# A change to a kernel

A Trainium2 kernel in Tile for eight cores. Each change is traced through the code before it is run; then its result is given, and at the end why.

## The inputs

From the reference program:

~~~python
kernel_name = 'mk_adj_resnorm_d1_adj_r2_447996'
_drawn_inputs = setup_float32
def setup_float32(seed: int=0):
    np.random.seed(seed)
    _w = jnp.asarray
    def _rec_inputs():
        import jax
        import jax.numpy as jnp
        _gk = jax.random.key(0)
        x = -0.0001538 + 1 * jax.random.normal(jax.random.fold_in(_gk, 1), (32, 256, 384), jnp.float32)
        _a = jax.random.bernoulli(jax.random.fold_in(_gk, 2), 0.03125, (32, 256, 256))
        _a = jnp.logical_or(_a, jnp.swapaxes(_a, -1, -2))
        _a = jnp.logical_or(_a, jnp.eye(256, dtype=bool))
        _af = _a.astype(jnp.float32)
        _af = _af * jax.random.uniform(jax.random.fold_in(_gk, 3), (32, 256, 256), jnp.float32, 0.05, 4.42607)
        adj = _af
        return (x, adj)
    x, adj = _rec_inputs()
    def _L0_gnn_setup():
        import jax, jax.numpy as jnp
        import numpy as np
        NUM_HEADS = 12
        HIDDEN = 384
        HEAD = HIDDEN // NUM_HEADS
        SCALE = HIDDEN ** (-0.5)
        key = jax.random.key(0)
        ks = jax.random.split(key, 8)
        B, N = (16, 256)
        std = HIDDEN ** (-0.5)
        return {'x': jax.random.normal(ks[0], (B, N, HIDDEN), dtype=jnp.float32), 'encoding_bias': jax.random.normal(ks[1], (B, N, N), dtype=jnp.float32), 'Wq': jax.random.normal(ks[2], (HIDDEN, HIDDEN), dtype=jnp.float32) * std, 'Wk': jax.random.normal(ks[3], (HIDDEN, HIDDEN), dtype=jnp.float32) * std, 'Wv': jax.random.normal(ks[4], (HIDDEN, HIDDEN), dtype=jnp.float32) * std, 'bv': jax.random.normal(ks[5], (HIDDEN,), dtype=jnp.float32) * 0.01, 'Wo': jax.random.normal(ks[6], (HIDDEN, HIDDEN), dtype=jnp.float32) * std, 'bo': jax.random.normal(ks[7], (HIDDEN,), dtype=jnp.float32) * 0.01}
    _L0_gnn_all = _L0_gnn_setup()
    _L0_gnn_in = {k: v for k, v in _L0_gnn_all.items() if k in ('Wq', 'Wk', 'Wv', 'bv', 'Wo', 'bo')}
    del _L0_gnn_all
    return {'x': x, 'adj': adj, 'L0_gnn_Wq': _L0_gnn_in['Wq'], 'L0_gnn_Wk': _L0_gnn_in['Wk'], 'L0_gnn_Wv': _L0_gnn_in['Wv'], 'L0_gnn_bv': _L0_gnn_in['bv'], 'L0_gnn_Wo': _L0_gnn_in['Wo'], 'L0_gnn_bo': _L0_gnn_in['bo']}
def setup_float32(seed=0):
    import zlib
    import numpy as np
    out = dict(_drawn_inputs(seed))
    spreads = {}
    factors = {'L0_gnn_bv': 5.199, 'L0_gnn_bo': 5.737}
    for name, (base, spread) in spreads.items():
        noise = np.random.default_rng([zlib.crc32(name.encode()), seed]).standard_normal(out[name].shape)
        drawn = base * np.exp(spread * noise) if base else spread * noise
        out[name] = jnp.asarray(drawn.astype(out[name].dtype))
    for name, factor in factors.items():
        out[name] = (out[name] * factor).astype(out[name].dtype)
    return out
def setup_inputs():
    return {k: jnp.asarray(v).astype(jnp.bfloat16) for k, v in setup_float32(0).items()}
~~~

## The kernel

This version passes the check below.

~~~python
import concourse.bass as bass
from concourse import mybir
from concourse.libnrt import (
    PhysicalAddress,
    get_dma_mask_from_physical,
    logical_to_physical_core_id,
)
from concourse.masks import make_identity
BF16 = mybir.dt.bfloat16
F32 = mybir.dt.float32
ALU = mybir.AluOpType
AF = mybir.ActivationFunctionType
ENG = mybir.EngineType
N_CORES = 8
B, N, H = 32, 256, 384
WARM = 5
HEADS, HD = 12, 32
VW = HD + 2
WS = H // N_CORES
E_HI, R_LO, R_HI = 1e13, 1e-30, 1e15
BPC = B // N_CORES
SCALE = H ** -0.5
EPS = 1e-5
def input_shard_spec():
    rows = (("core_a", "core_b", "hbm"), None)
    return {"L0_gnn_Wv": rows, "L0_gnn_Wo": rows}
def bcast(ap, shape):
    return ap.broadcast_to(shape)
def kernel(tc, ins, outs):
    nc = tc.nc
    x, adj, out = ins["x"], ins["adj"], outs[0]
    w_in = {k: ins["L0_gnn_W" + k] for k in "qkvo"}
    with (
        tc.sbuf_pool(name="const", bufs=1) as const,
        tc.sbuf_pool(name="work", bufs=3) as work,
        tc.sbuf_pool(name="small", bufs=4) as small,
        tc.psum_pool(name="ps_s", bufs=1) as ps_s,
        tc.psum_pool(name="ps_o", bufs=1) as ps_o,
        tc.psum_pool(name="ps_m", bufs=3) as ps_m,
    ):
        ident = const.tile([128, 128], BF16, name="ident")
        make_identity(nc, ident[:])
        zero = const.tile([128, 512], BF16, name="zero")
        nc.vector.memset(zero[:], 0.0)
        mhalf = const.tile([128, 2], F32, name="mhalf")
        nc.gpsimd.memset(mhalf[:], -0.5)
        xa = const.tile([128, BPC, 2, H], BF16, name="xa")
        xs = [xa[:, b] for b in range(BPC)]
        xb = [const.tile([128, 2, H], BF16, name=f"xb{b}") for b in range(BPC)]
        adja = const.tile([128, BPC, 2, N], BF16, name="adja")
        adjs = [adja[:, b] for b in range(BPC)]
        recs = const.tile([128, BPC * 3, 8, 2], F32, name="recs")
        esum = const.tile([128, 2 * BPC], F32, name="esum")
        ajunk = const.tile([128, 2 * N], BF16, name="ajunk")
        okall = const.tile([128, N_CORES], F32, name="okall")
        okme = okall[:, 0:1]
        ones = const.tile([128, 1], F32, name="ones")
        nc.gpsimd.memset(okall[:], 1.0)
        nc.gpsimd.memset(ones[:], 1.0)
        wa = {k: const.tile([128, 3, H], BF16, name=f"w{k}") for k in "qk"}
        wsh = const.tile([WS, 2, H], BF16, name="wsh")
        wmine = const.tile([128, 2, 3, WS], BF16, name="wmine")
        wvo = const.tile([128, N_CORES, 2, 3, WS], BF16, name="wvo")
        bvb = const.tile([128, H], BF16, name="bvb")
        bob = const.tile([128, H], BF16, name="bob")
        def load_w(eng, k, lo, hi):
            eng.dma_start(
                out=wa[k][:, lo:hi], in_=w_in[k][lo * 128 : hi * 128, :].rearrange("(o p) i -> p o i", p=128)
            )
        def load_x(eng, rank, lo, hi):
            eng.dma_start(
                out=xa[:, lo:hi],
                in_=x[rank * BPC + lo : rank * BPC + hi].rearrange("b (p t) h -> p b (t h)", t=2),
            )
        def load_adj(eng, rank, lo, hi):
            eng.dma_start(
                out=adja[:, lo:hi],
                in_=adj[rank * BPC + lo : rank * BPC + hi].rearrange("b (p t) m -> p b (t m)", t=2),
            )
        nc.gpsimd.dma_start(out=bvb[:], in_=ins["L0_gnn_bv"][:].unsqueeze(0).broadcast_to([128, H]))
        nc.gpsimd.dma_start(out=bob[:], in_=ins["L0_gnn_bo"][:].unsqueeze(0).broadcast_to([128, H]))
        for arm in tc.SwitchCoreId([ENG.SP, ENG.Activation], n=128):
            rank = arm.logical % 8
            load_x(nc.sync, rank, 0, 1)
            load_w(nc.scalar, "q", 0, 1)
            load_w(nc.sync, "k", 0, 1)
            for i, k in enumerate("vo"):
                nc.sync.dma_start(out=wsh[:, i], in_=w_in[k][:, :])
            load_adj(nc.scalar, rank, 0, 1)
            load_w(nc.sync, "q", 1, 3)
            load_w(nc.sync, "k", 1, 3)
            load_x(nc.sync, rank, 1, 2)
            load_adj(nc.sync, rank, 1, 2)
            load_x(nc.sync, rank, 2, BPC)
            load_adj(nc.sync, rank, 2, BPC)
        v1 = [const.tile([128, 2, HEADS, VW], BF16, name=f"v1{b}") for b in range(BPC)]
        for b in range(BPC):
            nc.gpsimd.memset(v1[b][:, 0, :, HD:VW], 1.0)
            nc.gpsimd.memset(v1[b][:, 1, :, HD : HD + 1], 1.0)
            nc.gpsimd.memset(v1[b][:, 1, :, HD + 1 : VW], 0.0)
        xT = [const.tile([128, 3, N], BF16, name=f"xT{b}") for b in range(BPC)]
        wT = const.tile([128, 2, 3, H], BF16, name="wT")
        E = [const.tile([128, 2 * N], BF16, name=f"E{b}") for b in range(BPC)]
        qk = {(b, g): const.tile([128, 2, N], BF16, name=f"qk{b}{g}") for b in range(BPC) for g in range(3)}
        rounds = [(b, [t]) for b in range(BPC) for t in range(2)]
        every = [const.tile([128, N_CORES, len(ts) * H], BF16, name=f"every{r}") for r, (b, ts) in enumerate(rounds)]
        wslot = {k: i for i, k in enumerate("qk")}
        def transpose_w(parts):
            pt = ps_m.tile([128, len(parts), 3, 128], BF16, name="pm")
            for i, (k, o) in enumerate(parts):
                for ic in range(3):
                    nc.tensor.transpose(pt[:, i, ic, :], wa[k][:, o, ic * 128 : (ic + 1) * 128], ident[:])
            def evacuate(copies):
                for i, (k, o) in enumerate(parts):
                    copies[i % len(copies)](out=wT[:, wslot[k], :, o * 128 : (o + 1) * 128], in_=pt[:, i])
            return evacuate
        def transpose_shards():
            pt = ps_m.tile([128, 2, 3, WS], BF16, name="pm")
            for i in range(2):
                for ic in range(3):
                    nc.tensor.transpose(
                        pt[:, i, ic, :], wsh[:, i, ic * 128 : (ic + 1) * 128], ident[0:WS, 0:WS]
                    )
            return lambda copy: copy(out=wmine[:], in_=pt[:])
        def gather_shards(cc):
            sem = cc.sems[len(rounds) + 1]
            inc = cc.remote_dma_broadcast_einops(
                wvo[:].rearrange("p r i c o -> p r (i c o)"),
                wmine[:].rearrange("p i c o -> p (i c o)"),
                remote_sem=sem,
                repeat="R p f -> S p R f",
            )
            cc.wait_inc(sem, inc, acquire=[wvo[:]])
        def transpose_x(b):
            pt = ps_m.tile([128, 3, N], BF16, name="pm")
            for ic in range(3):
                for t in range(2):
                    nc.tensor.transpose(
                        pt[:, ic, t * 128 : (t + 1) * 128], xs[b][:, t, ic * 128 : (ic + 1) * 128], ident[:]
                    )
            return lambda copy: copy(out=xT[b][:], in_=pt[:])
        def adj_exp(b):
            pt = ps_m.tile([128, 2, 2, 128], BF16, name="pm")
            for s in range(2):
                for t in range(2):
                    nc.tensor.transpose(
                        pt[:, s, t, :],
                        adjs[b][:, t, :].rearrange("p (m s) -> p s m", s=2)[:, s, :],
                        ident[:],
                    )
            return lambda: nc.scalar.activation(
                out=E[b][:],
                in_=pt[:].rearrange("p a b c -> p (a b c)"),
                func=AF.Exp,
                accum_out=esum[:, b : b + 1],
            )
        def project_qk(b, g):
            pq = ps_m.tile([128, 2, N], F32, name="pm")
            for i in range(2):
                for ic in range(3):
                    nc.tensor.matmul(
                        pq[:, i, :],
                        lhsT=wT[:, i, ic, g * 128 : (g + 1) * 128],
                        rhs=xT[b][:, ic, :],
                        start=ic == 0,
                        stop=ic == 2,
                    )
            return lambda copy: copy(out=qk[b, g][:], in_=pq[:])
        def project_v(b, s):
            pv = ps_m.tile([128, H], F32, name="pm")
            for ic in range(3):
                nc.tensor.matmul(
                    pv[:],
                    lhsT=xT[b][:, ic, s * 128 : (s + 1) * 128],
                    rhs=wvo[:, :, 0, ic, :],
                    start=ic == 0,
                    stop=ic == 2,
                )
            return lambda: nc.vector.tensor_tensor(
                out=v1[b][:, s, :, 0:HD],
                in0=pv[:].rearrange("p (h d) -> p h d", d=HD),
                in1=bvb[:].rearrange("p (h d) -> p h d", d=HD),
                op=ALU.add,
            )
        def scores(b, g):
            ss = [ps_s.tile([128, 2, 2, N], F32, name=f"s_ps{hp}") for hp in range(2)]
            for s in range(2):
                for j in range(4):
                    r = slice(32 * j, 32 * j + 32)
                    nc.tensor.matmul(
                        ss[j // 2][:, j % 2, s, :],
                        lhsT=qk[b, g][r, 1, s * 128 : (s + 1) * 128],
                        rhs=qk[b, g][r, 0, :],
                        start=True,
                        stop=True,
                        tile_position=(32 * j, 0),
                    )
            return ss
        def new_pair(name):
            return [work.tile([128, 2, 2, N], BF16, name=name, bufs=6) for _ in range(2)]
        def exponent(ss, p_sb, hp, n):
            nc.scalar.activation(
                out=p_sb[hp][:].rearrange("p a b c -> p (a b) c")[:, :, n],
                in_=ss[hp][:].rearrange("p a b c -> p (a b) c")[:, :, n],
                func=AF.Exp,
                scale=SCALE,
            )
        def weigh(b, p_sb, p_w, hp, n, eng=nc.vector):
            weights = E[b][:].rearrange("p (b c) -> p b c", b=2)[:, :, n].unsqueeze(1)
            eng.tensor_tensor(
                out=p_w[hp][:, :, :, n],
                in0=p_sb[hp][:, :, :, n],
                in1=weights.broadcast_to([128, 2, 2, n.stop - n.start]),
                op=ALU.mult,
            )
        def attend(b, g, pws, ts, bank=None):
            if bank is None:
                bank = ps_o.tile([128, 512], F32, name="po")[:]
            po = bank[:, 0 : 8 * VW].rearrange("p (a b) -> p a b", b=VW)
            for j in range(4):
                for t in ts:
                    for s in range(2):
                        nc.tensor.matmul(
                            po[:, t * 4 + j, :],
                            lhsT=pws[j // 2][:, j % 2, s, t * 128 : (t + 1) * 128],
                            rhs=v1[b][:, s, g * 4 + j, :],
                            start=s == 0,
                            stop=s == 1,
                        )
            on = work.tile([128, 8, HD], BF16, name="on", bufs=3)
            r = slice(4 * ts[0], 4 * ts[-1] + 4)
            rec = recs[:, b * 3 + g, r]
            nc.vector.reciprocal(out=rec, in_=po[:, r, HD:VW])
            def normalize():
                nc.vector.tensor_tensor(
                    out=on[:, r],
                    in0=po[:, r, 0:HD],
                    in1=rec[:, :, 0:1].broadcast_to([128, 4 * len(ts), HD]),
                    op=ALU.mult,
                )
            return bank, on, normalize
        def transpose_o(b, g, bank, on, ts):
            pt = bank[:, 384:512].bitcast(BF16).rearrange("p (t n) -> p t n", t=2)
            for t in ts:
                nc.tensor.transpose(pt[:, t, :], on[:, 4 * t : 4 * t + 4, :].rearrange("p h d -> p (h d)"), ident[:])
            tt = slice(ts[0], ts[-1] + 1)
            return lambda copy: copy(out=oTs[b][:, tt, g, :], in_=pt[:, tt])
        def project_out(b, t, py, parts):
            for c in parts:
                if c < 0:
                    nc.tensor.matmul(py[:], lhsT=ident[:], rhs=xb[b][:, t, :], start=True, stop=False)
                else:
                    nc.tensor.matmul(
                        py[:], lhsT=oTs[b][:, t, c, :], rhs=wvo[:, :, 1, c, :], start=False, stop=c == 2
                    )
        def new_bank():
            return ps_m.tile([128, 512], F32, name="pm")[:]
        def new_out():
            return ps_m.tile([128, H], F32, name="pm")
        def statistics(py):
            st = small.tile([128, 6], F32, name="st")
            nc.vector.bn_stats(out=st[:], in_=py[:])
            return st
        def moments(st, shift=False):
            mv = small.tile([128, 2], F32, name="mv")
            nc.vector.bn_aggr(out=mv[:], in_=st[:])
            veps = small.tile([128, 1], F32, name="veps")
            rstd = small.tile([128, 1], F32, name="rstd")
            nc.gpsimd.tensor_scalar(veps[:], mv[:, 1:2], EPS, None, ALU.add)
            nc.gpsimd.tensor_tensor(out=rstd[:], in0=veps[:], in1=mhalf[:, 0:1], op=ALU.pow)
            if not shift:
                return mv, rstd
            nmr = small.tile([128, 1], F32, name="nmr")
            nc.gpsimd.tensor_scalar(nmr[:], mv[:, 0:1], rstd[:], -1.0, ALU.mult, ALU.mult)
            return mv, rstd, nmr
        def copy_out(py):
            ysb = work.tile([128, H], F32, name="ysb", bufs=4)
            nc.scalar.copy(out=ysb[:], in_=py[:])
            return ysb
        def layer_norm(st, ysb, res, t):
            mv, rstd = moments(st)
            nc.gpsimd.tensor_scalar(res[:, t, :], ysb[:], mv[:, 0:1], rstd[:], ALU.subtract, ALU.mult)
        for b in range(BPC):
            nc.gpsimd.tensor_tensor(
                out=xb[b][:], in0=xs[b][:], in1=bob[:].unsqueeze(1).broadcast_to([128, 2, H]), op=ALU.add
            )
        ress = [const.tile([128, 2, H], BF16, name=f"res{b}") for b in range(BPC)]
        oTs = [const.tile([128, 2, 3, 128], BF16, name=f"oT{b}") for b in range(BPC)]
        def exchange(cc, sem):
            b, ts = rounds[sem]
            cols = slice(ts[0] * H, (ts[-1] + 1) * H)
            tt = slice(ts[0], ts[-1] + 1)
            nc.sync.dma_start(out=out[b].rearrange("(p t) h -> p t h", t=2)[:, tt, :], in_=ress[b][:, tt, :])
            for arm in tc.SwitchCoreId([ENG.Pool, ENG.SP], n=128):
                rank = arm.logical % 8
                dst = logical_to_physical_core_id(arm.logical - rank, arm.node_id_4, trn_type="TRN2")
                if rank:
                    pa = PhysicalAddress.from_phys(dst)
                    cc.remote_dma(
                        every[sem][:, rank, :],
                        ress[b][:].rearrange("p t h -> p (t h)")[:, cols],
                        remote_sem=cc.sems[sem],
                        pid=pa.pnc,
                        routing_id=pa.rid,
                        dma_engine_mask=get_dma_mask_from_physical(arm.pa.phys, dst),
                    )
                else:
                    cc.wait_entry_barrier(synchronizes=[every[sem][:]])
                    inc = 0
                    for r in range(1, 8):
                        peer = logical_to_physical_core_id(arm.logical + r, arm.node_id_4, trn_type="TRN2")
                        inc += bin(get_dma_mask_from_physical(peer, dst)).count("1")
                    cc.wait_inc(cc.sems[sem], inc, acquire=[every[sem][:]])
                    nc.sync.dma_start(
                        out=out[:, :, :].rearrange("(r b) (p t) h -> p r b (t h)", b=BPC, t=2)[:, 1:, b, cols],
                        in_=every[sem][:, 1:, :],
                    )
        def check_adj(b):
            nc.scalar.activation(
                out=ajunk[:],
                in_=adjs[b].rearrange("p t m -> p (t m)"),
                func=AF.Exp,
                scale=-1.0,
                accum_out=esum[:, BPC + b : BPC + b + 1],
            )
        def check_rows():
            r, rh = (recs[:, :, :, i] for i in range(2))
            shape = [128, BPC * 3, 8]
            ge, ok, half, pad = (small.tile(shape, F32, name=n, bufs=1) for n in ("ge", "ok", "half", "pad"))
            okr = small.tile([128, 1], F32, name="okr", bufs=1)
            etop = small.tile([128, 1], F32, name="etop", bufs=1)
            nc.vector.tensor_scalar(ge[:], r, R_LO, None, ALU.is_ge)
            nc.vector.tensor_scalar(half[:], rh, 1.0 / 128, None, ALU.is_equal)
            nc.vector.scalar_tensor_tensor(ok[:], r, R_HI, ge[:], ALU.is_le, ALU.mult)
            nc.vector.scalar_tensor_tensor(pad[:], r, 1.0 / 256, half[:], ALU.is_equal, ALU.mult)
            nc.vector.tensor_reduce(out=etop[:], in_=esum[:], axis=mybir.AxisListType.X, op=ALU.max)
            nc.vector.tensor_tensor(out=ok[:], in0=ok[:], in1=pad[:], op=ALU.subtract)
            nc.vector.tensor_reduce(out=okr[:], in_=ok[:], axis=mybir.AxisListType.XY, op=ALU.min)
            nc.vector.scalar_tensor_tensor(okme, etop[:], E_HI, okr[:], ALU.is_le, ALU.mult)
        def exchange_ok(cc):
            for arm in tc.SwitchCoreId([ENG.Pool], n=128):
                rank = arm.logical % 8
                dst = logical_to_physical_core_id(arm.logical - rank, arm.node_id_4, trn_type="TRN2")
                if rank:
                    pa = PhysicalAddress.from_phys(dst)
                    cc.remote_dma(
                        okall[:, rank : rank + 1],
                        okme,
                        remote_sem=cc.sems[len(rounds)],
                        pid=pa.pnc,
                        routing_id=pa.rid,
                        dma_engine_mask=get_dma_mask_from_physical(arm.pa.phys, dst),
                    )
                else:
                    inc = 0
                    for r in range(1, 8):
                        peer = logical_to_physical_core_id(arm.logical + r, arm.node_id_4, trn_type="TRN2")
                        inc += bin(get_dma_mask_from_physical(peer, dst)).count("1")
                    cc.wait_inc(cc.sems[len(rounds)], inc, acquire=[okall[:]])
        def recompute(i):
            xi = work.tile([128, 2, H], BF16, name="f_x", bufs=1)
            ai = work.tile([128, 2, N], BF16, name="f_a", bufs=1)
            nc.sync.dma_start(out=xi[:], in_=x[bass.ds(i, 1)].rearrange("o (p t) h -> p (o t) h", t=2))
            nc.sync.dma_start(out=ai[:], in_=adj[bass.ds(i, 1)].rearrange("o (p t) m -> p (o t) m", t=2))
            xbi = work.tile([128, 2, H], BF16, name="f_xb", bufs=1)
            nc.gpsimd.tensor_tensor(
                out=xbi[:], in0=xi[:], in1=bob[:].unsqueeze(1).broadcast_to([128, 2, H]), op=ALU.add
            )
            xTi = work.tile([128, 3, N], BF16, name="f_xT", bufs=1)
            pt = ps_m.tile([128, 3, N], BF16, name="pm")
            for ic in range(3):
                for t in range(2):
                    nc.tensor.transpose(
                        pt[:, ic, t * 128 : (t + 1) * 128], xi[:, t, ic * 128 : (ic + 1) * 128], ident[:]
                    )
            nc.vector.tensor_copy(out=xTi[:], in_=pt[:])
            qki = work.tile([128, 3, 2, N], BF16, name="f_qk", bufs=1)
            for g in range(3):
                pq = ps_m.tile([128, 2, N], F32, name="pm")
                for w in range(2):
                    for ic in range(3):
                        nc.tensor.matmul(
                            pq[:, w, :],
                            lhsT=wT[:, w, ic, g * 128 : (g + 1) * 128],
                            rhs=xTi[:, ic, :],
                            start=ic == 0,
                            stop=ic == 2,
                        )
                nc.scalar.copy(out=qki[:, g], in_=pq[:])
            vi = work.tile([128, 2, H], BF16, name="f_v", bufs=1)
            for s in range(2):
                pv = ps_m.tile([128, H], F32, name="pm")
                for ic in range(3):
                    nc.tensor.matmul(
                        pv[:],
                        lhsT=xTi[:, ic, s * 128 : (s + 1) * 128],
                        rhs=wvo[:, :, 0, ic, :],
                        start=ic == 0,
                        stop=ic == 2,
                    )
                nc.vector.tensor_tensor(out=vi[:, s], in0=pv[:], in1=bvb[:], op=ALU.add)
            resi = work.tile([128, 2, H], BF16, name="f_res", bufs=1)
            for t in range(2):
                on = work.tile([128, H], BF16, name="f_on", bufs=1)
                for g in range(3):
                    sp = [ps_s.tile([128, 2, 2, N], F32, name=f"s_ps{hp}") for hp in range(2)]
                    for j in range(4):
                        nc.tensor.matmul(
                            sp[j // 2][:, j % 2, 0, :],
                            lhsT=qki[32 * j : 32 * j + 32, g, 0, t * 128 : (t + 1) * 128],
                            rhs=qki[32 * j : 32 * j + 32, g, 1, :],
                            start=True,
                            stop=True,
                            tile_position=(32 * j, 0),
                        )
                    a = work.tile([128, 4, N], F32, name="f_s", bufs=1)
                    mx, big, den, keep = (
                        small.tile([128, 4, 1], F32, name=n, bufs=1) for n in ("f_mx", "f_big", "f_den", "f_keep")
                    )
                    for hp in range(2):
                        for m in range(2):
                            nc.vector.scalar_tensor_tensor(
                                a[:, 2 * hp : 2 * hp + 2].rearrange("p j (m s) -> p j m s", s=2)[:, :, :, m],
                                sp[hp][:, :, 0, m * 128 : (m + 1) * 128],
                                SCALE,
                                ai[:, t, :]
                                .rearrange("p (m s) -> p s m", s=2)[:, m : m + 1, :]
                                .broadcast_to([128, 2, 128]),
                                ALU.mult,
                                ALU.add,
                            )
                    nc.vector.tensor_reduce(out=mx[:], in_=a[:], axis=mybir.AxisListType.X, op=ALU.max)
                    nc.vector.tensor_reduce(
                        out=big[:], in_=a[:], axis=mybir.AxisListType.X, op=ALU.max, apply_absolute_value=True
                    )
                    nc.vector.tensor_tensor(
                        out=a[:], in0=a[:], in1=mx[:].broadcast_to([128, 4, N]), op=ALU.subtract
                    )
                    nc.scalar.activation(out=a[:], in_=a[:], func=AF.Exp)
                    nc.vector.tensor_reduce(out=den[:], in_=a[:], axis=mybir.AxisListType.X, op=ALU.add)
                    nc.vector.tensor_scalar(keep[:], big[:], 0.0, None, ALU.not_equal)
                    nc.vector.reciprocal(out=den[:], in_=den[:])
                    nc.vector.tensor_tensor(out=den[:], in0=den[:], in1=keep[:], op=ALU.mult)
                    pn = work.tile([128, 4, N], BF16, name="f_p", bufs=1)
                    nc.vector.tensor_tensor(
                        out=pn[:], in0=a[:], in1=den[:].broadcast_to([128, 4, N]), op=ALU.mult
                    )
                    pp = ps_m.tile([128, 4, 2, 128], BF16, name="pm")
                    pT = work.tile([128, 4, 2, 128], BF16, name="f_pT", bufs=1)
                    for j in range(4):
                        for s in range(2):
                            nc.tensor.transpose(
                                pp[:, j, s, :], pn[:, j, :].rearrange("p (m s) -> p s m", s=2)[:, s, :], ident[:]
                            )
                    nc.vector.tensor_copy(out=pT[:], in_=pp[:])
                    oo = ps_o.tile([128, 512], F32, name="po")
                    for j in range(4):
                        h = 4 * g + j
                        for s in range(2):
                            nc.tensor.matmul(
                                oo[:, j * HD : (j + 1) * HD],
                                lhsT=pT[:, j, s, :],
                                rhs=vi[:, s, h * HD : (h + 1) * HD],
                                start=s == 0,
                                stop=s == 1,
                            )
                    nc.vector.tensor_copy(
                        out=on[:, g * 128 : (g + 1) * 128].rearrange("p (j d) -> p j d", d=HD), in_=oo[:, 0:128].rearrange("p (j d) -> p j d", d=HD)
                    )
                po = ps_m.tile([128, 3, 128], BF16, name="pm")
                oT = work.tile([128, 3, 128], BF16, name="f_oT", bufs=1)
                for c in range(3):
                    nc.tensor.transpose(po[:, c, :], on[:, c * 128 : (c + 1) * 128], ident[:])
                nc.vector.tensor_copy(out=oT[:], in_=po[:])
                py = ps_m.tile([128, H], F32, name="pm")
                nc.tensor.matmul(py[:], lhsT=ident[:], rhs=xbi[:, t, :], start=True, stop=False)
                for c in range(3):
                    nc.tensor.matmul(py[:], lhsT=oT[:, c, :], rhs=wvo[:, :, 1, c, :], start=False, stop=c == 2)
                ysb = copy_out(py)
                layer_norm(statistics(ysb), ysb, resi, t)
            nc.sync.dma_start(out=out[bass.ds(i, 1)].rearrange("o (p t) h -> p (o t) h", t=2), in_=resi[:])
        steps = [(b, g) for b in range(BPC) for g in range(3)]
        acopy, vcopy = nc.scalar.copy, nc.vector.tensor_copy
        copies = {"a": acopy, "v": vcopy}
        full, halves = slice(0, N), [slice(0, 128), slice(128, N)]
        plan = (
            "X0 Wq0 Wk0 x0 wq0:a wk0:v L l:v R Q0 q0:a J0 j0 Wq1k1 wq1k1:v S0 E0 Q1 q1:v Wq2k2 wq2k2:v"
            " M0.0 M0.1"
            " S1 E1 Q2 q2:a K0 X1 V0.0 V0.1 x1 v0.0 v0.1 M1.0 M1.1"
            " S2 E2 Q3 q3:a A0 n0 J1 j1 K1 V1.0 O0 M2.0 o0 M2.1 v1.0 Q4 q4:a"
            " S3 E3 A1 n1 V1.1 M3.0 X2 O1 o1 v1.1 M3.1 x2 Q5 q5:a"
            " S4 E4 A2 B3 n2 n3 Q6 q6:a M4.0 O2 O3 o2 o3 M4.1"
            " S5 E5 K2 J2 A4 n4 Y0.0 y0.0 j2 M5.0 V2.0 O4 o4 M5.1 s0.0 Q7 q7:a"
            " S6 E6 A5 g0.0 n5 Z0 v2.0 V2.1 Y0.1 y0.1 K3 M6.0 O5 o5 v2.1 M6.1 s0.1 Q8 q8:a"
            " S7 E7 A6 g0.1 n6 Z1 X3 Y1.0 y1.0 x3:v M7.0 J3 O6 o6 M7.1 j3 s1.0 Q9 q9:a"
            " S8 E8 A7 g1.0 n7 Z2 Y1.1 y1.1 M8.0 V3.0 O7 o7 M8.1 s1.1 Q10 q10:a"
            " S9 E9 A8 g1.1 n8 Z3 v3.0 V3.1 Q11 M9.0 q11:a O8 o8 v3.1 M9.1"
            " S10 E10 Y2.0 s2.0 A9 t2.0 n9 M10.0 S11 F0 a2.0 O9 M10.1 o9 Z4 F1 Y2.1 s2.1 N0.0 t2.1 N0.1 A10 n10 G0.0 B0"
            " m0 N1.0 N1.1 G0.1 O10 o10:a U0 u0:a a2.1 Z5 G1.0 C0 h0 B1 i0 m1 U1 u1:a G1.1 C1 D0 T0 h1 i1 D1 T1"
        )
        def run(cc, plan):
            ss, psb, pws, on, ev, py = {}, {}, {}, {}, {}, {}
            for token in plan.split():
                op, arg = token[0], token[1:]
                key, _, how = arg.partition(":")
                if op == "S":
                    ss[int(arg)] = scores(*steps[int(arg)])
                elif op == "E":
                    i = int(arg)
                    psb[i], pws[i] = new_pair("p_sb"), new_pair("p_w")
                    for hp in range(2):
                        exponent(ss[i], psb[i], hp, full)
                elif op == "M":
                    i, hp = (int(v) for v in arg.split("."))
                    weigh(steps[i][0], psb[i], pws[i], hp, full)
                elif op == "F":
                    i = len(steps) - 1
                    if arg == "0":
                        psb[i], pws[i] = new_pair("p_sb"), new_pair("p_w")
                    for hp in range(2):
                        exponent(ss[i], psb[i], hp, halves[int(arg)])
                elif op == "N":
                    i = len(steps) - 1
                    half, hp = (int(v) for v in arg.split("."))
                    args = (steps[i][0], psb[i], pws[i], hp, halves[half])
                    weigh(*args, nc.gpsimd if half and hp else nc.vector)
                elif op == "A":
                    i = int(arg)
                    *on[i], ev["n" + arg] = attend(*steps[i], pws[i], [0, 1])
                elif op == "O":
                    i = int(arg)
                    ev["o" + arg] = transpose_o(*steps[i], *on[i], [0, 1])
                elif op in "oux":
                    ev[op + key](copies[how or "v"])
                elif op == "W":
                    ev["w" + arg] = transpose_w([(arg[k], int(arg[k + 1])) for k in range(0, len(arg), 2)])
                elif op == "w":
                    ev[op + key]([copies[c] for c in how])
                elif op == "L":
                    ev["l"] = transpose_shards()
                elif op == "l":
                    ev["l"](copies[how])
                elif op == "R":
                    gather_shards(cc)
                elif op == "Q":
                    ev["q" + arg] = project_qk(*steps[int(arg)])
                elif op == "q":
                    ev[op + key](copies[how])
                elif op == "X":
                    ev["x" + arg] = transpose_x(int(arg))
                elif op == "J":
                    ev["j" + arg] = adj_exp(int(arg))
                elif op == "V":
                    ev["v" + arg] = project_v(*(int(v) for v in arg.split(".")))
                elif op == "Y":
                    b, t = (int(v) for v in arg.split("."))
                    py[arg] = new_out()
                    project_out(b, t, py[arg], (-1, 0, 1, 2))
                elif op == "y":
                    b, t = (int(v) for v in arg.split("."))
                    py[arg] = copy_out(py[arg])
                elif op == "s":
                    ev["s" + arg] = statistics(py[arg])
                elif op == "g":
                    b, t = (int(v) for v in arg.split("."))
                    layer_norm(ev["s" + arg], py[arg], ress[b], t)
                elif op == "Z":
                    exchange(cc, int(arg))
                elif op == "G":
                    b = BPC - 1
                    c, t = (int(v) for v in arg.split("."))
                    if c == 0:
                        py[t] = new_out()[:] if t == 0 else ps_s.tile(
                            [128, 2, 2, N], F32, name="s_ps1"
                        )[:, 0].rearrange("p a b -> p (a b)")[:, 0:H]
                    project_out(b, t, py[t], (1,) if c else (-1, 0))
                elif token == "B3":
                    *on[3], ev["n3"] = attend(*steps[3], pws[3], [0, 1], new_bank())
                elif op == "B":
                    i, t = len(steps) - 1, int(arg)
                    if t == 0:
                        banks = ps_s.tile([128, 2, 2, N], F32, name="s_ps0")
                        bank = banks[:, 0].rearrange("p a b -> p (a b)")
                    else:
                        bank = new_bank()
                    *on[t - 2], ev["m" + arg] = attend(*steps[i], pws[i], [t], bank)
                elif op == "U":
                    t = int(arg)
                    ev["u" + arg] = transpose_o(*steps[-1], *on[t - 2], [t])
                elif op == "C":
                    project_out(BPC - 1, int(arg), py[int(arg)], (2,))
                elif op == "K":
                    check_adj(int(arg))
                elif op == "t":
                    ev["t" + arg] = moments(ev["s" + arg], shift=True)
                elif op == "a":
                    b, t = (int(v) for v in arg.split("."))
                    rstd, shift = ev["t" + arg][1:]
                    nc.scalar.activation(
                        out=ress[b][:, t, :], in_=py[arg][:], func=AF.Identity, scale=rstd[:], bias=shift[:]
                    )
                elif op == "h":
                    ev["h" + arg] = statistics(py[int(arg)])
                elif op == "i":
                    ev["i" + arg] = moments(ev["h" + arg])
                elif op == "D":
                    b, t = BPC - 1, int(arg)
                    mv, rstd = ev["i" + arg]
                    nc.vector.tensor_scalar(ress[b][:, t, :], py[t][:], mv[:, 0:1], rstd[:], ALU.subtract, ALU.mult)
                elif op == "T":
                    exchange(cc, len(rounds) - 2 + int(arg))
                else:
                    ev[token]()
        with (
            tc.collective(
                replica_groups=[list(range(8))], shared_outs=[e[:] for e in every] + [okall[:], wvo[:]], sems=len(rounds) + 2
            ) as cc,
            tc.manual_schedule(engines={ENG.PE, ENG.DVE, ENG.Activation, ENG.SP, ENG.Pool}),
        ):
            warm = ps_s.tile([128, 2, 2, N], F32, name="s_ps1")
            for _ in range(WARM):
                nc.tensor.matmul(warm[:, 0], lhsT=zero[:, 0:128], rhs=zero[:], start=True, stop=True)
            run(cc, plan)
            check_rows()
            exchange_ok(cc)
        bad = small.tile([128, N_CORES], F32, name="bad", bufs=1)
        badp = small.tile([128, 1], F32, name="badp", bufs=1)
        badi = small.tile([1, 1], mybir.dt.int32, name="badi", bufs=1)
        nc.vector.tensor_scalar(bad[:], okall[:], 1.0, 0.0, ALU.not_equal, ALU.add, accum_out=badp[:])
        pb = ps_m.tile([1, 1], F32, name="pm")
        nc.tensor.matmul(pb[:], lhsT=badp[:], rhs=ones[:], start=True, stop=True)
        nc.vector.tensor_copy(out=badi[:], in_=pb[:])
        count = nc.values_load(badi[:], min_val=0, max_val=128 * N_CORES)
        with tc.If(count > 0):
            with tc.For_i(0, B) as i:
                recompute(i)
~~~

## The check

Each version is built for the chip and then run in the instruction-level simulator with its race detector on. The run must end, and the outputs must be finite and agree with the reference within bounds. A version can fail by a data race, a semaphore race, a deadlock, NaN or inf, wrong values, a read of memory that it has not written, or a refusal by the build. The simulator fills memory that was never written with NaN and refuses most reads of bytes that still belong to an earlier tile. Tile gives a tile its slot at its first write; tiles of one tag take their slots in the order in which the code first writes them, while other ready work may be reordered; a deadlock over slots is found when the kernel is built. The race detector takes semaphore waits and drains, with what follows from them, as order. Queue order serves between TensorE's matmuls and transposes, except in the row-tile case below; on another engine it does not order a compute instruction's write after an earlier compute instruction's read, whatever the distance. It also counts as data races, when nothing orders them, two engines on one PSUM bank and 32-partition quadrant, reads included; two matmuls from different row tiles of one tiling mode into one bank and quadrant; and two Pool instructions in which different Q7 cores both read or both write the same 16 partitions, the cores being counted from each operand's start partition. A wait on an engine's compute instruction covers its earlier compute instructions. Most reads of SBUF or PSUM bytes last written under another tensor's name are refused, padding included.

## Change 1, to the kernel above

~~~diff
--- before.py
+++ after.py
@@ -17,7 +17,7 @@
 HEADS, HD = 12, 32
 VW = HD + 2
 WS = H // N_CORES
-E_HI, R_LO, R_HI = 1e13, 1e-30, 1e15
+E_HI, A_LO, R_LO, R_HI = 1e13, -29.0, 1e-30, 1e15
 BPC = B // N_CORES
 SCALE = H ** -0.5
 EPS = 1e-5
@@ -50,8 +50,8 @@
         adja = const.tile([128, BPC, 2, N], BF16, name="adja")
         adjs = [adja[:, b] for b in range(BPC)]
         recs = const.tile([128, BPC * 3, 8, 2], F32, name="recs")
-        esum = const.tile([128, 2 * BPC], F32, name="esum")
-        ajunk = const.tile([128, 2 * N], BF16, name="ajunk")
+        esum = const.tile([128, BPC], F32, name="esum")
+        alow = const.tile([128, 2 * 2 * N], BF16, name="alow")
         okall = const.tile([128, N_CORES], F32, name="okall")
         okme = okall[:, 0:1]
         ones = const.tile([128, 1], F32, name="ones")
@@ -315,28 +315,34 @@
                         out=out[:, :, :].rearrange("(r b) (p t) h -> p r b (t h)", b=BPC, t=2)[:, 1:, b, cols],
                         in_=every[sem][:, 1:, :],
                     )
-        def check_adj(b):
-            nc.scalar.activation(
-                out=ajunk[:],
-                in_=adjs[b].rearrange("p t m -> p (t m)"),
-                func=AF.Exp,
-                scale=-1.0,
-                accum_out=esum[:, BPC + b : BPC + b + 1],
-            )
+        def check_adj():
+            flat = adja[:].rearrange("p b t m -> p (b t) m")
+            half = flat.shape[1] // 2
+            low = alow[:].rearrange("p (c m) -> p c m", m=N)
+            nc.gpsimd.tensor_tensor(out=low, in0=flat[:, :half], in1=flat[:, half:], op=ALU.min)
+            width = 2 * N
+            while width >= 16:
+                nc.gpsimd.tensor_tensor(
+                    out=alow[:, 0:width], in0=alow[:, 0:width], in1=alow[:, width : 2 * width], op=ALU.min
+                )
+                width //= 2
         def check_rows():
             r, rh = (recs[:, :, :, i] for i in range(2))
             shape = [128, BPC * 3, 8]
             ge, ok, half, pad = (small.tile(shape, F32, name=n, bufs=1) for n in ("ge", "ok", "half", "pad"))
             okr = small.tile([128, 1], F32, name="okr", bufs=1)
             etop = small.tile([128, 1], F32, name="etop", bufs=1)
+            ebot = small.tile([128, 1], F32, name="ebot", bufs=1)
             nc.vector.tensor_scalar(ge[:], r, R_LO, None, ALU.is_ge)
             nc.vector.tensor_scalar(half[:], rh, 1.0 / 128, None, ALU.is_equal)
             nc.vector.scalar_tensor_tensor(ok[:], r, R_HI, ge[:], ALU.is_le, ALU.mult)
             nc.vector.scalar_tensor_tensor(pad[:], r, 1.0 / 256, half[:], ALU.is_equal, ALU.mult)
+            nc.vector.tensor_reduce(out=ebot[:], in_=alow[:, 0:16], axis=mybir.AxisListType.X, op=ALU.min)
             nc.vector.tensor_reduce(out=etop[:], in_=esum[:], axis=mybir.AxisListType.X, op=ALU.max)
             nc.vector.tensor_tensor(out=ok[:], in0=ok[:], in1=pad[:], op=ALU.subtract)
             nc.vector.tensor_reduce(out=okr[:], in_=ok[:], axis=mybir.AxisListType.XY, op=ALU.min)
-            nc.vector.scalar_tensor_tensor(okme, etop[:], E_HI, okr[:], ALU.is_le, ALU.mult)
+            nc.vector.scalar_tensor_tensor(okr[:], etop[:], E_HI, okr[:], ALU.is_le, ALU.mult)
+            nc.vector.scalar_tensor_tensor(okme, ebot[:], A_LO, okr[:], ALU.is_ge, ALU.mult)
         def exchange_ok(cc):
             for arm in tc.SwitchCoreId([ENG.Pool], n=128):
                 rank = arm.logical % 8
@@ -486,12 +492,12 @@
         plan = (
             "X0 Wq0 Wk0 x0 wq0:a wk0:v L l:v R Q0 q0:a J0 j0 Wq1k1 wq1k1:v S0 E0 Q1 q1:v Wq2k2 wq2k2:v"
             " M0.0 M0.1"
-            " S1 E1 Q2 q2:a K0 X1 V0.0 V0.1 x1 v0.0 v0.1 M1.0 M1.1"
-            " S2 E2 Q3 q3:a A0 n0 J1 j1 K1 V1.0 O0 M2.0 o0 M2.1 v1.0 Q4 q4:a"
+            " S1 E1 Q2 q2:a K X1 V0.0 V0.1 x1 v0.0 v0.1 M1.0 M1.1"
+            " S2 E2 Q3 q3:a A0 n0 J1 j1 V1.0 O0 M2.0 o0 M2.1 v1.0 Q4 q4:a"
             " S3 E3 A1 n1 V1.1 M3.0 X2 O1 o1 v1.1 M3.1 x2 Q5 q5:a"
             " S4 E4 A2 B3 n2 n3 Q6 q6:a M4.0 O2 O3 o2 o3 M4.1"
-            " S5 E5 K2 J2 A4 n4 Y0.0 y0.0 j2 M5.0 V2.0 O4 o4 M5.1 s0.0 Q7 q7:a"
-            " S6 E6 A5 g0.0 n5 Z0 v2.0 V2.1 Y0.1 y0.1 K3 M6.0 O5 o5 v2.1 M6.1 s0.1 Q8 q8:a"
+            " S5 E5 J2 A4 n4 Y0.0 y0.0 j2 M5.0 V2.0 O4 o4 M5.1 s0.0 Q7 q7:a"
+            " S6 E6 A5 g0.0 n5 Z0 v2.0 V2.1 Y0.1 y0.1 M6.0 O5 o5 v2.1 M6.1 s0.1 Q8 q8:a"
             " S7 E7 A6 g0.1 n6 Z1 X3 Y1.0 y1.0 x3:v M7.0 J3 O6 o6 M7.1 j3 s1.0 Q9 q9:a"
             " S8 E8 A7 g1.0 n7 Z2 Y1.1 y1.1 M8.0 V3.0 O7 o7 M8.1 s1.1 Q10 q10:a"
             " S9 E9 A8 g1.1 n8 Z3 v3.0 V3.1 Q11 M9.0 q11:a O8 o8 v3.1 M9.1"
@@ -590,7 +596,7 @@
                 elif op == "C":
                     project_out(BPC - 1, int(arg), py[int(arg)], (2,))
                 elif op == "K":
-                    check_adj(int(arg))
+                    check_adj()
                 elif op == "t":
                     ev["t" + arg] = moments(ev["s" + arg], shift=True)
                 elif op == "a":
~~~

### Trace

1. The hunks in order.
- Constants: `A_LO = -29.0` is added.
- Const tiles: `esum` goes from [128, 8] to [128, 4] F32. `ajunk` (1024 B per partition) goes, and `alow` [128, 1024] BF16 (2048 B) comes.
- `check_adj`: an ACT activation per batch becomes one Pool `tensor_tensor` min over all of `adja`, plus a halving loop over `alow`.
- `check_rows`: a new `small` tag `ebot`, a DVE min reduction of `alow[:, 0:16]`, an in-place write of `okr`, and a new last write of `okme`.
- Plan: `K0` becomes `K`; `K1`, `K2`, `K3` go.
- Dispatch: `check_adj()` takes no argument.
No PSUM bank, collective semaphore or DMA changes.

2. Names and parsing. Token `K` gives `op="K"`, `arg=""`, and `arg.partition(":")` gives `key=""`. No earlier branch takes "K": `op in "oux"` is false for it. The plan lines for S2, S5 and S6 no longer carry `K1`, `K2`, `K3`, so one call is made. `ajunk` had its only use in the removed activation, so no stale name remains.

3. Shapes of the first min. `adja` is [128, 4, 2, 256]. `"p b t m -> p (b t) m"` gives [128, 8, 256] with contiguous merged dims; `half` is 4. `flat[:, :4]` and `flat[:, 4:]` are each [128, 4, 256]. `low` is `alow` seen as [128, 4, 256], so 1024 elements are written, all of the tile. Shapes agree.

4. The loop by hand. `width` starts at 512: out 0:512, in0 0:512, in1 512:1024. Then 256: out 0:256, in1 256:512. A middle trip, 64: out 0:64, in1 64:128. The last trip is 16: out 0:16, in1 16:32. `width` becomes 8 and the loop stops. Six trips leave the minimum of each partition spread over columns 0:16, exactly what `alow[:, 0:16]` reads. Nothing is read above column 1024, and every column read was written by the first min.

5. Does the in-place form corrupt its own input? `out` and `in0` are the same bytes at the same positions and `in1` starts where `out` ends. Each element is read before its own result replaces it, and no other element depends on it. The split-half overlap described for VectorE copies concerns shifted operands, which these are not.

6. Are consecutive Pool trips ordered? The Trainium skill on the GPSIMD engine says consecutive Pool instructions do not synchronise the Q7 cores, and a read of another core's partitions needs a semaphore wait. Here every operand starts at partition 0 and spans 128, so each core reads only partitions it wrote. The trip at 256 reads columns 0:512, which the trip at 512 wrote; that is a tracked read after write on one tile, so Tile supplies the wait. That wait covers the trip's earlier read of 0:512 too, so the write of 0:256 after that read is ordered as well. The same holds down to width 16. The rule about different cores on the same 16 partitions is not met, since all start partitions agree.

7. Who writes `adja` before `K`? Three DMAs do, all in the `SwitchCoreId` arms before the plan: `load_adj(nc.scalar, rank, 0, 1)`, `load_adj(nc.sync, rank, 1, 2)`, `load_adj(nc.sync, rank, 2, BPC)`. They cover batches 0, 1 and 2 to 3. The Pool min reads all four under the name `adja`, so Tile gives it waits on all three. The other users of `adja` are PE transposes in `adj_exp`, which read SBUF only; reads beside reads do not conflict.

8. Can Pool stall for ever at `K`? In program order, Pool now waits early for the batch 2 to 3 load. That load sits on SP ahead of SP's first exchange and depends on no Pool result: its destination has no earlier reader or writer. Pool's shard gather `R` was written before `K`, so no other core's `wvo` waits behind this stall. Later Pool work (`g0.0`, `Z0`, `N1.1`) is delayed, not looped back. No cycle forms.

9. Waits that leave with the ACT checks. The removed activations waited for `adja` slices and wrote `ajunk` and `esum[:, 4:8]`. Does another ACT instruction lean on those? `j1` reads a PSUM tile and waits for PE, whose transposes wait for the DMAs themselves. Since Tile makes waits from accesses, none is lost.

10. `esum` after shrinking. `J0` to `J3` with `j0` to `j3` write columns 0 to 3 through `accum_out=esum[:, b : b + 1]`. The max reduction reads [128, 4], all written; no NaN column remains.

11. `check_rows` on DVE. `ebot` is F32 [128, 1], fed by a min of 16 BF16 values, so there is no low-precision sum. DVE reads `alow` after Pool's last trip by a cross-engine wait, and nothing writes `alow` afterwards. The `okr` step reads `okr` and writes it at the same single element after the reduction that made it. `okme` then reads `ebot` and `okr`, both DVE results with tracked dependences. The skill's VectorE page warns that queue position does not make a same-engine read safe; the tile dependences supply the wait. `exchange_ok` still comes after the final write of `okme`.

12. Values. `adj` is a mask times a uniform in 0.05 to 4.42607, so its minimum is 0, or positive in no harmful way. BF16 minima are selected exactly. `ebot >= -29` gives 1, and the product leaves the former `okr` test. So `count` stays 0 under the same conditions as before. The limit -29 agrees with the older `exp(-adj)` sum bound of 1e13, whose log is about 29.9.

13. Operands and space. Pool reads and writes SBUF only. `min` there is an elementwise BF16 operation; the skill classes elementwise work on GPSIMD as slower than on VectorE, not illegal, but gives no list of its ALU operations. `alow` adds 1024 B and `ebot` a padded 32 B or so. The const and work tiles come to roughly 180 KB against about 208 KiB, so there is room.

14. Weighing. No step ends in a fault. The riskiest new access is the Pool chain over `alow`, closed by `in0=alow[:, 0:width]` reading the preceding trip's output over the same partitions, which makes each trip wait for the last. The early wait on the whole `adja` costs time only. What remains open is Pool's acceptance of `min`. The forecast is a pass.

Verdict before the run: it passes the check (chance of passing: 86 in 100).

### Result

The version was refused by the build.

~~~text
AssertionError: tensor_tensor on nc.gpsimd: min with in0 dt.bfloat16, in1 dt.bfloat16 and out dt.bfloat16 has no Pool-engine datapath: with a floating-point out the Pool engine runs only pow, or add, subtract and mult on floating-point inputs (neuron-cc: NCC_IBIR766 "the Pool engine only supports pow/add/subtract/mult for float TensorTensor", or NCC_IXCG966 / NCC_IXCG083 when in0 is a 32- or 64-bit integer); use nc.vector.tensor_tensor
~~~

## Trying a fix

The message refuses a `tensor_tensor` on `nc.gpsimd` whose op is min and whose in0, in1 and out are all bfloat16: for a floating-point out, Pool runs only pow, add, subtract and mult. Change 1 set this off in the new `check_adj`. The first min reads `adja` and writes `alow`, both declared `BF16`, and the call in the `while` loop reads and writes `alow` alone. Both fit the message, which names no line; the first in the code is likely the one refused. Step 14 left the acceptance of `min` open without finding the fault. A repair that keeps the min tree has to put both calls on an engine with min. `nc.vector.tensor_tensor` is the form the message names, and it keeps the min tree, its limit and the removal of the ACT passes. The other printed Pool `tensor_tensor` calls use add, mult or pow.

~~~diff
--- before.py
+++ after.py
@@ -320,8 +320,8 @@
             half = flat.shape[1] // 2
             low = alow[:].rearrange("p (c m) -> p c m", m=N)
-            nc.gpsimd.tensor_tensor(out=low, in0=flat[:, :half], in1=flat[:, half:], op=ALU.min)
+            nc.vector.tensor_tensor(out=low, in0=flat[:, :half], in1=flat[:, half:], op=ALU.min)
             width = 2 * N
             while width >= 16:
-                nc.gpsimd.tensor_tensor(
+                nc.vector.tensor_tensor(
                     out=alow[:, 0:width], in0=alow[:, 0:width], in1=alow[:, width : 2 * width], op=ALU.min
                 )
~~~

Both min sites leave Pool, so the refused form is gone. All seven instructions now sit on VectorE, whose dependences through `alow` Tile tracks. At `K` VectorE waits for the three `adja` loads, which need no VectorE result, so no cycle forms. Sizes are unchanged from change 1, which adds about 1 KB. The remaining risk is a later fault that the build stop hid, for instance in the new `check_rows` lines; it looks small. Chance of passing: 93 in 100.

The patched version passed the check.

The pass bears out that the min calls on Pool, seven instructions at two sites, were what the build refused: each has the refused form, though the two sites were moved together and not tried apart. It also shows that the build accepts bfloat16 min on VectorE; the patched version was not run on a chip. The patch cures the fault for the check. It gives up the change's Pool placement: at `K`, VectorE now waits for the batch 2 to 3 load before `x1` and `M1.0`. The limit was tried only on entries that are never negative.

## Why change 1 failed

The case is decided by which operations an engine has for a dtype, and the build's message is where that rule comes from. It holds for the first min and for each of the six loop trips. Before the change the refused form did not occur: the adjacency check ran as a ScalarE `Exp` activation, and Pool had no min or max to run.

On a chip. The build refuses this version, so no program exists and nothing reaches a chip.

The trace in hindsight. Step 13 went wrong. It said `min` "is an elementwise BF16 operation" and that elementwise work on GPSIMD is "slower than on VectorE, not illegal", then admitted that no list of Pool ALU operations was at hand. Slowness was taken as a sign of legality. Step 14 was wrong that "No step ends in a fault"; it named "Pool's acceptance of `min`" as open and still forecast a pass at 86.

The printed code gave a hint, not the rule: the passing kernel's Pool `tensor_tensor` calls use only `ALU.add`, `ALU.mult` and `ALU.pow`, and its `ALU.min` and `ALU.max` appear only in `nc.vector.tensor_reduce`. A new operation on that engine was thus without precedent in the kernel.

Step 12 is also too strong in saying that `count` stays 0 "under the same conditions as before". The old test bounded a sum of `exp(-adj)` over 512 entries by 1e13, and the new one bounds each entry by -29. A lone entry of -29.5 among zeros passes the old test and fails the new one, and 512 entries of -28 do the reverse. The patched version keeps that difference. For the printed inputs, which are never negative, both tests hold, and the refusal does not turn on this.

To carry over. When a change moves elementwise work to `nc.gpsimd.tensor_tensor`, check the ALU operation together with the dtypes: with a floating-point out, Pool accepts only pow, or add, subtract and mult on floating-point inputs, so a bfloat16 `min` is refused.
